# Rescheduling of the second layer norm, its token transposes and the last two NF4 chunks around the end of attention and the start of the FFN

A Trainium2 kernel in raw Bass, reviewed for correctness before it was run.

## The reference

~~~python
import numpy as np
import jax
import jax.numpy as jnp
def _softmax(x, axis=-1):
    return jax.nn.softmax(x, axis=axis)
def _gelu(x):
    return jax.nn.gelu(x, approximate=True)
def _silu(x):
    return jax.nn.silu(x)
def _sigmoid(x):
    return jax.nn.sigmoid(x)
def _layernorm(x, axis=-1, eps=1e-05):
    m = jnp.mean(x, axis=axis, keepdims=True)
    v = jnp.var(x, axis=axis, keepdims=True)
    return (x - m) / jnp.sqrt(v + eps)
def _scatter_add(tgt, idx, src, axis=0):
    return tgt.at[idx].add(src)
def _segment_sum(src, seg, n):
    return jax.ops.segment_sum(src, seg, n)
kernel_name = 'mk_xattn_ffn_d1_seqx_r8_18c863'
def setup_inputs(seed: int=0):
    np.random.seed(seed)
    _w = jnp.asarray
    def _rec_inputs():
        import jax
        import jax.numpy as jnp
        _rk = jax.random.key(seed)
        x = 7.22e-05 + 1 * jax.random.normal(jax.random.fold_in(_rk, 1), (8, 128, 512), jnp.float32)
        _lenS = 128 - jax.random.randint(jax.random.fold_in(_rk, 7), (8,), 0, max(1, 128 // 4) + 1, jnp.int32)
        _lenS2 = 128 - jax.random.randint(jax.random.fold_in(_rk, 8), (8,), 0, max(1, 128 // 4) + 1, jnp.int32)
        _ctx_4096P = jax.random.normal(jax.random.fold_in(_rk, 11), (8, 16, 512), jnp.float32)
        _ctx_4096c = jax.random.dirichlet(jax.random.fold_in(_rk, 511), 0.3 * jnp.ones((16,), jnp.float32), (8, 128))
        _ctx_4096t = jnp.einsum('bsk,bkd->bsd', _ctx_4096c, _ctx_4096P)
        _ctx_4096t = _ctx_4096t * jax.lax.rsqrt(jnp.mean(jnp.square(_ctx_4096t)) + 1e-12) * 0.953939
        ctx_4096 = 4.13588e-05 + 0.999923 * (_ctx_4096t + 0.3 * jax.random.normal(jax.random.fold_in(_rk, 611), (8, 128, 512), jnp.float32))
        _validS = jnp.arange(128)[None, :] < _lenS[:, None]
        _validS2 = jnp.arange(128)[None, :] < _lenS2[:, None]
        _causal = jnp.tril(jnp.ones((128, 128), dtype=bool))
        mask_1x1xSxS2_bk0 = jnp.logical_not(jnp.broadcast_to(_validS2[0:1, None, None, :], (1, 1, 128, 128)))
        return (x, ctx_4096, mask_1x1xSxS2_bk0)
    x, ctx_4096, mask_1x1xSxS2_bk0 = _rec_inputs()
    def _L0_xattn_setup():
        import jax, jax.numpy as jnp
        import numpy as np
        B, T, D_MODEL = (1, 256, 512)
        NUM_Q_HEADS, NUM_KV_HEADS, KEY_SIZE = (32, 8, 128)
        ATTN_MULT = 0.08838834764831845
        MAX_ATTN_VAL = 30.0
        def rotate_half(x):
            x1, x2 = jnp.split(x, 2, axis=-1)
            return jnp.concatenate((-x2, x1), axis=-1)
        def apply_rope(x):
            b, t, h, d = x.shape
            exponents = jnp.arange(0, d, 2, dtype=jnp.float32)
            inv_freq = 1.0 / 10000.0 ** (exponents / d)
            pos = jnp.arange(t, dtype=jnp.float32)
            phase = pos[:, None] * inv_freq[None, :]
            phase = jnp.tile(phase, (1, 2))[None, :, None, :]
            return (x * jnp.cos(phase) + rotate_half(x) * jnp.sin(phase)).astype(x.dtype)
        key = jax.random.key(seed)
        ks = jax.random.split(key, 8)
        query = jax.random.normal(ks[0], (B, T, D_MODEL), dtype=jnp.float32)
        kk = jax.random.normal(ks[1], (B, T, D_MODEL), dtype=jnp.float32)
        vv = jax.random.normal(ks[2], (B, T, D_MODEL), dtype=jnp.float32)
        mask = jnp.tril(jnp.ones((T, T), dtype=bool))[None, None, :, :]
        s = 0.02
        Wq = jax.random.normal(ks[3], (D_MODEL, NUM_Q_HEADS * KEY_SIZE), dtype=jnp.float32) * s
        Wk = jax.random.normal(ks[4], (D_MODEL, NUM_KV_HEADS * KEY_SIZE), dtype=jnp.float32) * s
        Wv = jax.random.normal(ks[5], (D_MODEL, NUM_KV_HEADS * KEY_SIZE), dtype=jnp.float32) * s
        Wo = jax.random.normal(ks[6], (NUM_Q_HEADS * KEY_SIZE, D_MODEL), dtype=jnp.float32) * s
        return {'query': query, 'key': kk, 'value': vv, 'mask': mask, 'Wq': Wq, 'Wk': Wk, 'Wv': Wv, 'Wo': Wo}
    _L0_xattn_all = _L0_xattn_setup()
    _L0_xattn_in = {k: v for k, v in _L0_xattn_all.items() if k in ('Wq', 'Wk', 'Wv', 'Wo')}
    del _L0_xattn_all
    def _L0_ffn_setup():
        import jax, jax.numpy as jnp
        import numpy as np
        NF4_CODE = jnp.array([-1.0, -0.6961928009986877, -0.5250730514526367, -0.39491748809814453, -0.28444138169288635, -0.18477343022823334, -0.09105003625154495, 0.0, 0.07958029955625534, 0.16093020141124725, 0.24611230194568634, 0.33791524171829224, 0.44070982933044434, 0.5626170039176941, 0.7229568362236023, 1.0], dtype=jnp.float32)
        BLOCKSIZE = 64
        def nf4_quant_dequant(w):
            shape = w.shape
            flat = w.reshape(-1, BLOCKSIZE)
            absmax = jnp.max(jnp.abs(flat), axis=1, keepdims=True)
            normalized = flat / jnp.where(absmax == 0, 1.0, absmax)
            bounds = (NF4_CODE[:-1] + NF4_CODE[1:]) * 0.5
            idx = jnp.searchsorted(bounds, normalized)
            return (NF4_CODE[idx] * absmax).reshape(shape)
        key = jax.random.key(seed)
        k1, k2, k3, kx = jax.random.split(key, 4)
        D, H = (512, 1376)
        scale = 0.02
        w1 = jax.random.normal(k1, (H, D), jnp.float32) * scale
        w2 = jax.random.normal(k2, (H, D), jnp.float32) * scale
        w3 = jax.random.normal(k3, (D, H), jnp.float32) * scale
        x = jax.random.normal(kx, (2, 256, D), jnp.float32)
        return {'x': x, 'w1': w1, 'w2': w2, 'w3': w3}
    _L0_ffn_all = _L0_ffn_setup()
    _L0_ffn_in = {k: v for k, v in _L0_ffn_all.items() if k in ('w1', 'w2', 'w3')}
    del _L0_ffn_all
    return {'x': x, 'ctx_4096': ctx_4096, 'mask_1x1xSxS2_bk0': mask_1x1xSxS2_bk0, 'L0_xattn_Wq': _L0_xattn_in['Wq'], 'L0_xattn_Wk': _L0_xattn_in['Wk'], 'L0_xattn_Wv': _L0_xattn_in['Wv'], 'L0_xattn_Wo': _L0_xattn_in['Wo'], 'L0_ffn_w1': _L0_ffn_in['w1'], 'L0_ffn_w2': _L0_ffn_in['w2'], 'L0_ffn_w3': _L0_ffn_in['w3']}
def reference(x, ctx_4096, mask_1x1xSxS2_bk0, L0_xattn_Wq, L0_xattn_Wk, L0_xattn_Wv, L0_xattn_Wo, L0_ffn_w1, L0_ffn_w2, L0_ffn_w3):
    import jax
    import jax.numpy as jnp
    def _L0_xattn_ref(query, key, value, mask, Wq, Wk, Wv, Wo):
        import jax, jax.numpy as jnp
        import numpy as np
        B, T, D_MODEL = (1, 256, 512)
        NUM_Q_HEADS, NUM_KV_HEADS, KEY_SIZE = (32, 8, 128)
        ATTN_MULT = 0.08838834764831845
        MAX_ATTN_VAL = 30.0
        def rotate_half(x):
            x1, x2 = jnp.split(x, 2, axis=-1)
            return jnp.concatenate((-x2, x1), axis=-1)
        def apply_rope(x):
            b, t, h, d = x.shape
            exponents = jnp.arange(0, d, 2, dtype=jnp.float32)
            inv_freq = 1.0 / 10000.0 ** (exponents / d)
            pos = jnp.arange(t, dtype=jnp.float32)
            phase = pos[:, None] * inv_freq[None, :]
            phase = jnp.tile(phase, (1, 2))[None, :, None, :]
            return (x * jnp.cos(phase) + rotate_half(x) * jnp.sin(phase)).astype(x.dtype)
        b, t, _ = query.shape
        d = KEY_SIZE
        h, kv_h = (NUM_Q_HEADS, NUM_KV_HEADS)
        g = h // kv_h
        q = (query @ Wq).reshape(b, t, h, d)
        k = (key @ Wk).reshape(b, t, kv_h, d)
        v = (value @ Wv).reshape(b, t, kv_h, d)
        q = apply_rope(q)
        k = apply_rope(k)
        q = q.reshape(b, t, kv_h, g, d)
        logits = jnp.einsum('btkgd,bTkd->bkgtT', q, k).astype(jnp.float32)
        logits = logits * ATTN_MULT
        logits = MAX_ATTN_VAL * jnp.tanh(logits / MAX_ATTN_VAL)
        m = mask[:, :, None, :, :]
        logits = jnp.where(m, logits, -1e+30)
        weights = jax.nn.softmax(logits, axis=-1).astype(query.dtype)
        attn = jnp.einsum('bkgtT,bTkd->btkgd', weights, v)
        attn = attn.reshape(b, t, h * d)
        return attn @ Wo
    def _L0_ffn_ref(x, w1, w2, w3):
        import jax, jax.numpy as jnp
        import numpy as np
        NF4_CODE = jnp.array([-1.0, -0.6961928009986877, -0.5250730514526367, -0.39491748809814453, -0.28444138169288635, -0.18477343022823334, -0.09105003625154495, 0.0, 0.07958029955625534, 0.16093020141124725, 0.24611230194568634, 0.33791524171829224, 0.44070982933044434, 0.5626170039176941, 0.7229568362236023, 1.0], dtype=jnp.float32)
        BLOCKSIZE = 64
        def nf4_quant_dequant(w):
            shape = w.shape
            flat = w.reshape(-1, BLOCKSIZE)
            absmax = jnp.max(jnp.abs(flat), axis=1, keepdims=True)
            normalized = flat / jnp.where(absmax == 0, 1.0, absmax)
            bounds = (NF4_CODE[:-1] + NF4_CODE[1:]) * 0.5
            idx = jnp.searchsorted(bounds, normalized)
            return (NF4_CODE[idx] * absmax).reshape(shape)
        dq1 = nf4_quant_dequant(w1)
        dq2 = nf4_quant_dequant(w2)
        dq3 = nf4_quant_dequant(w3)
        gate = jnp.einsum('bsd,hd->bsh', x, dq1)
        up = jnp.einsum('bsd,hd->bsh', x, dq2)
        h = jax.nn.silu(gate) * up
        return jnp.einsum('bsh,dh->bsd', h, dq3)
    x = x + _L0_xattn_ref(_layernorm(x, axis=-1), ctx_4096, ctx_4096, mask_1x1xSxS2_bk0, L0_xattn_Wq, L0_xattn_Wk, L0_xattn_Wv, L0_xattn_Wo)
    x = x + _L0_ffn_ref(_layernorm(x, axis=-1), L0_ffn_w1, L0_ffn_w2, L0_ffn_w3)
    return x
_drawn_inputs = setup_inputs
def setup_inputs(seed=0):
    import zlib
    import numpy as np
    out = dict(_drawn_inputs(seed))
    spreads = {}
    factors = {}
    for name, (base, spread) in spreads.items():
        noise = np.random.default_rng([zlib.crc32(name.encode()), seed]).standard_normal(out[name].shape)
        drawn = base * np.exp(spread * noise) if base else spread * noise
        out[name] = jnp.asarray(drawn.astype(out[name].dtype))
    for name, factor in factors.items():
        out[name] = (out[name] * factor).astype(out[name].dtype)
    return out
~~~

## The kernel before

This version passed the check below.

Parts that the change does not touch are left out, as marked.

~~~python
import numpy as np
import concourse.bass as bass
import concourse.mybir as mybir
B, S, D = 8, 128, 512
TOK = B * S
KT = D // 128
NKV, G, DH = 8, 4, 128
NQ = NKV * G
HID = 1376
HT = -(-HID // 128)
HLAST = HID - 128 * (HT - 1)
BLK = 64
NFW = 11 * D
CH = 22 * BLK
NCHUNK = 3 * NFW // CH
MULT, CAP = 0.08838834764831845, 30.0
EPS = 1e-5
NF4_CODE = [-1.0, -0.6961928009986877, -0.5250730514526367, -0.39491748809814453, -0.28444138169288635,
            -0.18477343022823334, -0.09105003625154495, 0.0, 0.07958029955625534, 0.16093020141124725,
            0.24611230194568634, 0.33791524171829224, 0.44070982933044434, 0.5626170039176941,
            0.7229568362236023, 1.0]
def nf4_constants():
# ... lines 23 to 33 left out
def build(nc, x_d, ctx_t, wk_d, wv_d, wq_d, wo_d, nf_first, nf_rest, mask_t, table_d, out_d):
    from contextlib import ExitStack
    f32, f32r, u8 = mybir.dt.float32, mybir.dt.float32r, mybir.dt.uint8
    ALU, ACT, AX = mybir.AluOpType, mybir.ActivationFunctionType, mybir.AxisListType
    BOUNDS, STEPS = nf4_constants()
    ctx = ExitStack()
    with ctx:
        def sem(name):
            return ctx.enter_context(nc.semaphore(name))
        def sb(name, shape, dt=f32, where=ctx):
            return where.enter_context(nc.sbuf_tensor(name, shape, dt))
# ... lines 45 to 105 left out
        ks_d = nc.dram_tensor("ks_scratch", (NKV, 2, 128, 512), f32, kind="Internal").ap()
        vs_d = nc.dram_tensor("vs_scratch", (NKV, 2, 128, B // 2, DH), f32, kind="Internal").ap()
        dq12 = nc.dram_tensor("dq12_scratch", (128, 2 * NFW), f32, kind="Internal").ap()
        dq3 = nc.dram_tensor("dq3_scratch", (128, NFW), f32, kind="Internal").ap()
        bank = [ctx.enter_context(nc.psum_tensor(f"bank{i}", [128, 512], f32)) for i in range(5)]
        avp = ctx.enter_context(nc.psum_tensor("avp", [128, 2, 512], f32))
        trp = ctx.enter_context(nc.psum_tensor("trp", [128, 512], f32))
# ... lines 113 to 143 left out
        def steps_of_heads(eng, step):
            step(0, True, False)
            with eng.Fori(1, NKV - 1) as kv:
                step(kv, False, False)
            step(NKV - 1, False, True)
        NK = 16
        WQ0, WO0 = 24, 28
        NF_STEPS = 20
        def split(eng, n):
            if isinstance(n, int) and n <= WO0:
                wait(eng, piece_lo, (n + 1) // 2)
                wait(eng, piece_lo_dve, n // 2)
            else:
                eng.wait_ge(piece_lo, n - WO0 // 2)
        def source(n):
            if 4 <= n < 12:
                return early[:, n - 4, :], early_in[n - 4], 16
            return stage[:, n % 4, :], piece_in[n % 4], 16 * (1 if n < 4 else n // 4 - 1)
        def parts(n):
            k, c = n % 4, n // 4
            if c in (0, 2):
                return cth[:, k, c * 256:c * 256 + 512], ctl[:, k, c * 256:c * 256 + 512]
            if c < 6:
                i = {1: 0, 3: 1, 4: 0, 5: 1}[c]
                return wch[i][:, k, :], wcl[i][:, k, :]
            return wqh[:, k, :, :].rearrange("p k n -> p (k n)"), wql[:, k, :, :].rearrange("p k n -> p (k n)")
        STAGED = 20
        UNITS = [(0, 0), (1, 0), (0, 1), (1, 1)] + [(t, half) for t in range(2, HT) for half in range(2)]
        def units_of(t):
            return UNITS.index((t, 1)) + 1
        def nf_init(v):
            return range(15 * (v - 7) // 9, 15 * (v - 6) // 9) if v >= 7 else range(0)
        def nf_ffn(n):
            return range(15 * (n % 8) // 8, 15 * (n % 8 + 1) // 8)
        def nf_head(b):
            return {0: [], 7: [12, 13, 14]}.get(b, [2 * b - 2, 2 * b - 1])
        def wt_bank(n):
            return prj2[n % 2] if n < 2 else trg[n % 2]
        def xt_bank(b):
            return prj[b % 2][:, :] if b < 4 else avp[:, b % 2, :]
        @block.sync
        def _(sp):
            def piece(n, src, slot):
                split(sp, n - 3)
                sp.dma_start(stage[:, slot, :], src).then_inc(piece_in[slot], 16)
            def first_piece(n):
                table, back = [(ctx_t, 0), (wk_d, 4), (ctx_t, 4), (wk_d, 8), (wv_d, 16), (wv_d, 16), (wq_d, WQ0)][n // 4]
                if n >= 12:
                    split(sp, n - 3 if n >= 16 else n - 11)
                dst, arrived, _ = source(n)
                sp.dma_start(dst, table[n - back]).then_inc(arrived, 16)
            def nf_load(src, c):
                wait(sp, nf_above, 15 * c)
                sp.dma_start(nfv[:, :], src).then_inc(nf_in, 16)
            def nf_store(dst, c):
                wait(sp, nf_step, NF_STEPS * c + NF_STEPS)
                sp.dma_start(dst, nfa[:, :]).then_inc(nf_out, 16)
            def k_store(u):
                wait(sp, roped, u + 1)
# ... lines 203 to 240 left out
            def head(kv, first, last):
# ... lines 242 to 254 left out
                if last:
                    wait(sp, nf_out, 16 * 7)
                    for n in range(4):
                        weights_in(n)
                nf_load(nf_first[:, 3 * CH:4 * CH] if last else nf_rest[:, bass.ds(kv * CH, CH)], kv + 3)
                nf_store(dq12[:, bass.ds(kv * CH, CH)], kv + 2)
            def weights_in(n):
                if n < 4:
                    split(sp, 8 * NKV + 24)
                wait(sp, wt_done, n - 3)
                col = (n % 2) * NFW + (n // 2) * D
                sp.dma_start(stage[:, n % 4, :], dq12[:, col:col + D]).then_inc(piece_in[n % 4], 16)
            nf_load(nf_first[:, 2 * CH:3 * CH], 2)
            steps_of_heads(sp, head)
            wait(sp, nf_out, 16 * 10)
            for n in range(4, 2 * HT):
                if n == 12:
                    nf_store(dq3[:, 2 * CH:3 * CH], 10)
                    nf_load(nf_first[:, 4 * CH:5 * CH], 11)
                if n == 20:
                    nf_store(dq3[:, 3 * CH:4 * CH], 11)
                weights_in(n)
            wait(sp, nf_out, 16 * 12)
            w3v = dq3[:, 0:4 * HID].rearrange("p (i h) -> p i h", i=4)
            for n in range(HT):
                m = 2 * HT + n
                cols = 128 if n < HT - 1 else HLAST
                wait(sp, wt_done, m - 3)
                sp.dma_start(stage[:, m % 4, :].rearrange("p (i h) -> p i h", i=4)[:, :, 0:cols],
                             w3v[:, :, n * 128:n * 128 + cols]).then_inc(piece_in[m % 4], 16)
            for b in range(B):
                wait(sp, final_done, b + 1)
# ... lines 287 to 289 left out
        def _(pe):
            def three(out, pairs):
                n = len(pairs)
                for i, (wh, wl, mh, ml) in enumerate(pairs):
                    nc.tensor.matmul(out, wh, mh, start=i == 0, stop=False)
                    nc.tensor.matmul(out, wh, ml, start=False, stop=False)
                    last = nc.tensor.matmul(out, wl, mh, start=False, stop=i == n - 1)
                return last
            def transpose4(out, src, p=128):
                for i in range(4):
                    last = nc.tensor.transpose(out[0:p, i * 128:(i + 1) * 128], src(i), tab[:, 2, :])
                return last
            def q_unit(ru, g, half):
                wait(pe, cos_done, ru - 1)
# ... lines 304 to 318 left out
            for u in range(NK):
# ... lines 320 to 330 left out
                if 6 <= u < 14:
# ... lines 332 to 334 left out
                    if i == 0:
                        pe.wait_ge(masks, 2)
                        pe.wait_ge(tab_in, 16)
                    transpose4(trp, lambda k: nrm[:, i % 2, k * 128:(k + 1) * 128]).then_inc(xt_done, 1)
            for v in range(16):
                c, b = v // B, v % B
# ... lines 341 to 350 left out
            def head(kv, first, last):
                for b in range(B):
# ... lines 353 to 365 left out
                    if s in (0, 3):
                        for n in range(2):
                            slot = 2 + n if s == 0 else n
                            unit = j - 2 + n if s == 0 else j - 3 + n
                            if s == 0 and not prev:
                                continue
                            if s == 3 and h == 0 and n == 0:
                                split(pe, 8 * kv + WO0 + 4)
                            pe.wait_ge(at_lo, unit + 1)
                            wait(pe, y_done, unit - 1)
                            if n == 0:
                                out_mm(slot, range(G)).then_inc(out_done, 1)
                            else:
                                out_mm(slot, range(3))
                        if s == 0 and not prev:
                            pending = None
                        else:
                            pending = slot
                    else:
                        pending = None
                        if not (last and h == 1):
                            for n in range(2):
                                g = 2 * (s - 1) + n
                                if h == 1:
                                    split(pe, 8 * kv + 33 + g)
                                q_unit(8 * kv + NK + 4 * h + 4 + g, g, 1 - h)
                        elif s == 1:
                            weight_transposes(0)
                            weight_transposes(1)
                        else:
                            for i in range(4):
                                token_transposes(i)
                    pe.wait_ge(weights_done, j + 1)
                    if s == 0:
                        pe.wait_ge(v_in[h], 16 * kv + 16)
                    wait(pe, an_done, j)
                    for g in range(G):
                        av = nc.tensor.matmul(avp[:, g // 2, (g % 2) * (DH + 1):(g % 2 + 1) * (DH + 1)],
                                              eb[:, b % 2, g * 128:(g + 1) * 128], vcur[:, b, :],
                                              start=True, stop=True)
                    av.then_inc(av_done, 1)
                    if pending is not None:
                        out_mm(pending, range(3, G)).then_inc(out_done, 1)
            def weight_transposes(n):
                pe.wait_ge(piece_in[n % 4], 16 * (STAGED + n // 4 + 1))
                if n < 2:
                    pe.wait_ge(y_done, NKV * B - 4)
                elif n == 2:
                    pe.wait_ge(at_lo, NKV * B)
                elif n == 3:
                    pe.wait_ge(tanh_done, NKV * B)
                else:
                    pe.wait_ge(wt_lo, n - 1)
                transpose4(wt_bank(n), lambda k: stage[:, n % 4, k * 128:(k + 1) * 128]).then_inc(wt_done, 1)
            def token_transposes(b):
                pe.wait_ge(xn_done, B + b + 1)
                if b < 2:
                    pe.wait_ge(cos_done, NK + 4 * 2 * NKV)
                elif b == 4:
                    pe.wait_ge(an_done, NKV * B)
                if b in (2, 3, 6, 7):
                    pe.wait_ge(xt_lo, B + b - 1)
                transpose4(xt_bank(b), lambda k: sw[:, b % 2, k * 128:(k + 1) * 128]).then_inc(xt_done, 1)
            steps_of_heads(pe, head)
            n_steps = NKV * B
            pe.wait_ge(an_done, n_steps)
            pe.wait_ge(at_lo, n_steps - 1)
            transpose4(trp, lambda g: nrm[:, 1, g * 128:(g + 1) * 128]).then_inc(at_done, 1)
            def last_out(unit):
                pe.wait_ge(at_lo, unit + 1)
                pe.wait_ge(y_done, unit - 1)
                out_mm(unit % 4, range(G)).then_inc(out_done, 1)
            def hidden(n, w):
                t, half = UNITS[n]
                cs = slice(half * 512, (half + 1) * 512)
                if w == 0:
# ... lines 442 to 444 left out
                    wait(pe, h_done, n - 1)
                return three((prj, prj2)[w][n % 2][:, :],
                             [(wgh[:, t % 2, w, k, :], wgl[:, t % 2, w, k, :], xh[:, k, cs], xl[:, k, cs])
                              for k in range(KT)])
            last_out(n_steps - 2)
            hidden(0, 0)
            weight_transposes(2)
            weight_transposes(3)
            last_out(n_steps - 1)
            pe.wait_ge(y_done, n_steps - 1)
            hidden(0, 1).then_inc(gate_done, 1)
            hidden(1, 0)
            pe.wait_ge(y_done, n_steps)
            hidden(1, 1).then_inc(gate_done, 1)
            for b in range(4, B):
                token_transposes(b)
            for n in range(2, len(UNITS)):
                t, half = UNITS[n]
                if n == 3:
                    weight_transposes(4)
                    weight_transposes(5)
                if n > 3 and half == 0 and t < HT - 1:
                    weight_transposes(2 * t + 2)
                    weight_transposes(2 * t + 3)
                hidden(n, 0)
                hidden(n, 1).then_inc(gate_done, 1)
            def w3_transposes(n):
                m = 2 * HT + n
                p = 128 if n < HT - 1 else HLAST
                pe.wait_ge(piece_in[m % 4], 16 * (STAGED + m // 4 + 1))
                wait(pe, wt_lo, m - 1)
                transpose4(trg[m % 2], lambda i: stage[:, m % 4, i * 128:i * 128 + p], p).then_inc(wt_done, 1)
            def down(b, n, o):
                p = 128 if n < HT - 1 else HLAST
                ah, al = hh[0:p, n, b * 128:(b + 1) * 128], hl[0:p, n, b * 128:(b + 1) * 128]
                nc.tensor.matmul(o, ah, w3h[0:p, n, :], start=n == 0, stop=False)
                nc.tensor.matmul(o, ah, w3l[0:p, n, :], start=False, stop=False)
                return nc.tensor.matmul(o, al, w3h[0:p, n, :], start=False, stop=n == HT - 1)
            outs = [prj[0], prj[1], prj2[0], prj2[1]]
            w3_transposes(0)
# ... lines 485 to 501 left out
        def _(act):
            def nf_above_bound(c, i):
                wait(act, nf_step, NF_STEPS * c + (4 if i < 2 else 3 + i))
                nc.scalar.activation(nfp[:, i % 2, :], nfv[:, :], ACT.Sign, bias=bnd[:, i:i + 1])\
                    .then_inc(nf_above, 1)
            def swap(ru, slot):
                act.wait_ge(proj_done, ru + 1)
                wait(act, roped, ru - 1)
                nc.scalar.activation(sw[0:64, slot, :], prj[slot][64:128, :], ACT.Copy)
                nc.scalar.activation(sw[64:128, slot, :], prj[slot][0:64, :], ACT.Copy).then_inc(swapped, 1)
            for u in range(NK):
                swap(u, u % 2)
                if 6 <= u < 14:
                    i = u - 6
                    act.wait_ge(xt_done, i + 1)
                    nc.scalar.activation(xh[:, :, i * 128:(i + 1) * 128],
                                         trp[:, :].rearrange("p (k t) -> p k t", k=KT), ACT.Copy).then_inc(xt_hi, 1)
                if u == 0:
                    act.wait_ge(consts, 3)
                for i in range(10 * u // NK, 10 * (u + 1) // NK):
                    nf_above_bound(0, i)
            for v in range(16):
                act.wait_ge(vproj_done, v + 1)
                wait(act, v_out[v % 4], 16 * (v // 4))
                nc.scalar.activation(vst[:, v % 4, :], prj2[v % 2][:, :], ACT.Copy).then_inc(v_copied, 1)
                if v < 5:
                    nf_above_bound(0, 10 + v)
                for i in nf_init(v):
                    nf_above_bound(1, i)
            for g in range(G):
                swap(NK + g, g % 2)
            def head(kv, first, last):
                for b in range(B):
# ... lines 535 to 539 left out
                    nc.scalar.activation(eb[:, b % 2, :], eb[:, b % 2, :], ACT.Exp, scale=CAP).then_inc(exp_done, 1)
                    if not (first and b == 0):
                        act.wait_ge(at_done, j)
                        wait(act, out_done, j - 4)
                        nc.scalar.activation(ath[:, (b + 3) % 4, :], trp[:, :], ACT.Copy).then_inc(at_hi, 1)
                    for i in nf_head(b)[0:1]:
                        nf_above_bound(kv + 2, i)
                    if s in (1, 2) and not (last and h == 1):
                        swap(8 * kv + NK + 4 * h + 4 + 2 * (s - 1), 0)
                    for i in nf_head(b)[1:]:
                        nf_above_bound(kv + 2, i)
                    if s in (1, 2) and not (last and h == 1):
                        swap(8 * kv + NK + 4 * h + 5 + 2 * (s - 1), 1)
                    if last and b == 5:
                        weight_hi(0)
                        weight_hi(1)
                    if last and b == 6:
                        for i in range(4):
                            token_hi(i)
            def weight_hi(n):
                act.wait_ge(wt_done, n + 1)
                if n >= 4:
                    act.wait_ge(gate_done, units_of(n // 2 - 2))
                nc.scalar.activation(wgh[:, n // 2 % 2, n % 2, :, :],
                                     wt_bank(n)[:, :].rearrange("p (k h) -> p k h", k=KT), ACT.Copy).then_inc(wt_hi, 1)
            def token_hi(b):
                act.wait_ge(xt_done, B + b + 1)
                nc.scalar.activation(xh[:, :, b * 128:(b + 1) * 128],
                                     xt_bank(b).rearrange("p (k t) -> p k t", k=KT), ACT.Copy).then_inc(xt_hi, 1)
            def silu(n):
                act.wait_ge(gate_done, n + 1)
                wait(act, h_done, n - 1)
                nc.scalar.activation(sg[:, n % 2, :], prj[n % 2][:, :], ACT.Silu).then_inc(silu_done, 1)
            steps_of_heads(act, head)
            n_steps = NKV * B
            act.wait_ge(at_done, n_steps)
            act.wait_ge(out_done, n_steps - 4)
            nc.scalar.activation(ath[:, 3, :], trp[:, :], ACT.Copy).then_inc(at_hi, 1)
            weight_hi(2)
            weight_hi(3)
            for n in range(len(UNITS)):
                t, half = UNITS[n]
                if n == 2:
                    for b in range(4, B):
                        token_hi(b)
                if n == 3:
                    weight_hi(4)
                    weight_hi(5)
                if n > 3 and half == 0 and t < HT - 1:
                    weight_hi(2 * t + 2)
                    weight_hi(2 * t + 3)
                silu(n)
                if n < 16:
                    for i in nf_ffn(n):
                        nf_above_bound(10 + n // 8, i)
            for n in range(HT):
                m = 2 * HT + n
                p = 128 if n < HT - 1 else HLAST
                act.wait_ge(wt_done, m + 1)
                if n == 0:
                    act.wait_ge(gate_done, 2 * HT)
                nc.scalar.activation(w3h[0:p, n, :].rearrange("h (a r q) -> h a q r", a=2, q=2),
                                     trg[m % 2][0:p, :].rearrange("h (a q r) -> h a q r", a=2, q=2), ACT.Copy)\
                    .then_inc(wt_hi, 1)
        @block.vector
        def _(dve):
            def as_f32(ap):
                return ap.bitcast(f32)
            def batches(table):
                return table.rearrange("p (o t) -> p o t", o=1).to_broadcast([128, 4, S])
            def blocks(ap):
                return ap.rearrange("p (b e) -> p b e", e=BLK)
            def spread(ap):
                return ap.rearrange("p (b o) -> p b o", o=1).to_broadcast([128, CH // BLK, BLK])
            def nf(c, i):
                if i == 0:
                    dve.wait_ge(nf_in, 16 * c + 16)
                if i > 0 or not isinstance(c, int) or c > 0:
                    dve.wait_ge(nf_step, NF_STEPS * c + i)
                if i == 0:
                    op = nc.vector.tensor_reduce(nfm[:, :], blocks(nfv[:, :]), axis=AX.X, op=ALU.max,
                                                 apply_absolute_value=True)
                elif i == 1:
                    op = nc.vector.scalar_tensor_tensor(nfg[:, :], nfm[:, :], 0.0, nfm[:, :], ALU.is_equal, ALU.add)
                elif i == 2:
                    op = nc.vector.reciprocal(nfr[:, :], nfg[:, :])
                elif i == 3:
                    op = nc.vector.tensor_tensor(blocks(nfv[:, :]), blocks(nfv[:, :]), spread(nfr[:, :]), ALU.mult)
# ... lines 628 to 677 left out
            nc.vector.tensor_tensor(sinq[:, :], tab[:, 1, :], keep[:, :], ALU.mult).then_inc(masks, 1)
            def ln_stats(k, tokens):
                for b in tokens:
                    last = nc.vector.bn_stats(stat[:, b, :], y[:, b, :])
# ... lines 682 to 697 left out
                dve.wait_ge(ln_step, 6 * k + 6)
            def normalise(b, to):
                nc.vector.tensor_scalar(to[:, b % 2, :], y[:, b, :], mv[:, b, 0:1], rstd[:, b:b + 1],
                                        ALU.subtract, ALU.mult).then_inc(xn_done, 1)
            def token_lo(b, round, src):
                dve.wait_ge(xt_hi, 8 * round + b + 1)
                ts = slice(b * 128, (b + 1) * 128)
# ... lines 705 to 708 left out
            for u in range(NK):
# ... lines 710 to 717 left out
                if 6 <= u < 14:
                    i = u - 6
                    token_lo(i, 0, trp[:, :])
                    if i + 2 < B:
                        dve.wait_ge(xt_done, i + 1)
                        normalise(i + 2, nrm)
                if 8 <= u < 12:
# ... lines 725 to 750 left out
            def head(kv, first, last):
                for b in range(B):
# ... lines 753 to 758 left out
                    for n in range(2):
                        if b in (1, 2):
# ... lines 761 to 765 left out
                            piece(g, 2 * kv + 6, woh[:, g, :])
                        if b in (3, 4) and not last:
                            g = 2 * (b - 3) + n
                            if g == 0:
                                dve.wait_ge(proj_done, 8 * kv + NK + 8)
                            piece(g, 2 * kv + 7, wqh[:, g, :, :].rearrange("p k n -> p (k n)"))
                    for i in nf_head(b)[0:1]:
                        nf(kv + 2, 4 + i)
                    if b == 0:
                        for i in range(3):
                            nf(kv + 2, i)
                    def project(n):
                        if s in (0, 3):
                            if s == 0 and not prev:
                                return
                            unit = j - 2 + n if s == 0 else j - 3 + n
                            batch = (b - 2 + n) % 8 if s == 0 else b - 3 + n
                            dve.wait_ge(out_done, unit + 1)
                            nc.vector.tensor_tensor(y[:, batch, :], prj2[n][:, :], y[:, batch, :], ALU.add)\
                                .then_inc(y_done, 1)
                        elif not (last and h == 1):
                            g = 2 * (s - 1) + n
                            cos_part(8 * kv + NK + 4 * h + 4 + g, g % 2, qT[:, 1 - h, g, :], cosq[:, :])
                    if last and b == 6:
                        for i in range(4):
                            token_lo(i, 1, xt_bank(i))
                            if i < 2:
                                dve.wait_ge(xt_done, B + i + 1)
                                normalise(i + 2, sw)
                    project(0)
                    dve.wait_ge(av_done, j + 1)
                    nc.vector.reciprocal(rs[:, :].rearrange("p (a c) -> p a c", a=2),
                                         avp[:, :, DH:2 * (DH + 1):DH + 1]).then_inc(recip_done, 1)
                    dve.wait_ge(recip_done, j + 1)
                    nc.vector.tensor_tensor(
                        nrm[:, b % 2, :].rearrange("p (a c d) -> p a c d", a=2, c=2),
                        avp[:, :, 0:2 * (DH + 1)].rearrange("p a (c d) -> p a c d", c=2)[:, :, :, 0:DH],
                        rs[:, :].rearrange("p (a c o) -> p a c o", a=2, c=2).to_broadcast([128, 2, 2, DH]),
                        ALU.mult).then_inc(an_done, 1)
                    for i in nf_head(b)[1:]:
                        nf(kv + 2, 4 + i)
                    project(1)
                    if last and b == 5:
                        weight_lo(0)
                        weight_lo(1)
                        dve.wait_ge(y_done, NKV * B - 4)
                        ln_stats(1, range(4))
                        normalise(0, sw)
                        normalise(1, sw)
            def weight_lo(n):
                dve.wait_ge(wt_hi, n + 1)
                nc.vector.tensor_tensor(wgl[:, n // 2 % 2, n % 2, :, :],
                                        wt_bank(n)[:, :].rearrange("p (k h) -> p k h", k=KT),
                                        as_f32(wgh[:, n // 2 % 2, n % 2, :, :]), ALU.subtract).then_inc(wt_lo, 1)
            def last_y(unit):
                dve.wait_ge(out_done, unit + 1)
                nc.vector.tensor_tensor(y[:, unit % 8, :], prj2[unit % 2][:, :], y[:, unit % 8, :], ALU.add)\
                    .then_inc(y_done, 1)
            steps_of_heads(dve, head)
            n_steps = NKV * B
            dve.wait_ge(at_hi, n_steps)
            nc.vector.tensor_tensor(atl[:, 3, :], trp[:, :], as_f32(ath[:, 3, :]), ALU.subtract).then_inc(at_lo, 1)
            last_y(n_steps - 2)
            weight_lo(2)
            weight_lo(3)
            last_y(n_steps - 1)
            dve.wait_ge(y_done, n_steps)
            ln_stats(2, range(4, B))
            normalise(4, sw)
            normalise(5, sw)
            def hidden(n):
                t, half = UNITS[n]
                dve.wait_ge(silu_done, n + 1)
                wait(dve, h_lo, n - 1)
                nc.vector.tensor_tensor(hf[:, n % 2, :], prj2[n % 2][:, :], sg[:, n % 2, :], ALU.mult)\
                    .then_inc(h_done, 1)
                dve.wait_ge(h_done, n + 1)
                nc.vector.tensor_copy(hh[:, t, half * 512:(half + 1) * 512], hf[:, n % 2, :]).then_inc(h_hi, 1)
            for n in range(len(UNITS)):
                t, half = UNITS[n]
                if n == 2:
                    for b in range(4, B):
                        token_lo(b, 1, xt_bank(b))
                        if b < 6:
                            dve.wait_ge(xt_done, B + b + 1)
                            normalise(b + 2, sw)
                if n == 3:
                    weight_lo(4)
                    weight_lo(5)
                if n > 3 and half == 0 and t < HT - 1:
                    weight_lo(2 * t + 2)
                    weight_lo(2 * t + 3)
                if n in (0, 8):
                    for i in range(4):
                        nf(10 + n // 8, i)
                hidden(n)
                if n < 16:
                    for i in nf_ffn(n):
                        nf(10 + n // 8, 4 + i)
                    if n % 8 == 7:
                        nf(10 + n // 8, 19)
            for n in range(HT):
                m = 2 * HT + n
                p = 128 if n < HT - 1 else HLAST
                dve.wait_ge(wt_hi, m + 1)
                nc.vector.tensor_tensor(w3l[0:p, n, :].rearrange("h (a r q) -> h a q r", a=2, q=2),
                                        trg[m % 2][0:p, :].rearrange("h (a q r) -> h a q r", a=2, q=2),
                                        as_f32(w3h[0:p, n, :]).rearrange("h (a r q) -> h a q r", a=2, q=2),
                                        ALU.subtract).then_inc(wt_lo, 1)
            outs = [prj[0], prj[1], prj2[0], prj2[1]]
# ... lines 876 to 879 left out
        def _(pool):
# ... lines 881 to 883 left out
            def flat(ap):
                return ap.rearrange("p k n -> p (k n)")
            def rope(ru, slot, dst, sin):
                pool.wait_ge(swapped, ru + 1)
                part = sw[:, slot, :].rearrange("p (b t) -> p b t", b=4)
                nc.gpsimd.tensor_tensor(part, part, sin.rearrange("p (o t) -> p o t", o=1).to_broadcast([128, 4, S]),
                                        ALU.mult).then_inc(sin_done, 1)
                pool.wait_ge(cos_done, ru + 1)
                pool.wait_ge(sin_done, ru + 1)
                nc.gpsimd.tensor_tensor(dst, dst, sw[:, slot, :], ALU.add).then_inc(roped, 1)
            def first_low(n):
                pool.wait_ge(piece_hi, n + 1)
                hi, lo = parts(n)
                nc.gpsimd.tensor_tensor(lo, source(n)[0], hi.bitcast(f32), ALU.subtract).then_inc(piece_lo, 1)
            def power(k, tokens):
                pool.wait_ge(ln_var, k + 1)
                bs = slice(tokens[0], tokens[-1] + 1)
                nc.gpsimd.tensor_tensor(guess[:, bs], veps[:, bs], half_neg[:, bs], ALU.pow).then_inc(ln_guess, 1)
            def nf_scale(c, i, what, by):
                pool.wait_ge(nf_step, NF_STEPS * c + i)
                blocks = what[:, :].rearrange("p (b e) -> p b e", e=BLK)
                nc.gpsimd.tensor_tensor(blocks, blocks, by[:, :].rearrange("p (b o) -> p b o", o=1)
                                        .to_broadcast([128, CH // BLK, BLK]), ALU.mult).then_inc(nf_step, 1)
            for n in range(0, 16, 2):
                first_low(n)
            pool.wait_ge(tab_in, 16)
            for u in range(NK):
                rope(u, u % 2, qT[:, u % 8 // 4, u % 4, :], tab[:, 1, :])
                if u == 2:
                    power(0, range(B))
                if u in (8, 10):
                    first_low(u + 8)
# ... lines 916 to 920 left out
            def head(kv, first, last):
                for b in range(B):
# ... lines 923 to 928 left out
                    for n in range(2):
                        if b in (1, 2):
                            g = 2 * (b - 1) + n
                            low(g, woh[:, g, :], wol[:, g, :], 8 * kv + WO0 + g)
                        if b in (3, 4) and not last:
                            g = 2 * (b - 3) + n
                            low(g, flat(wqh[:, g, :, :]), flat(wql[:, g, :, :]), 8 * kv + 32 + g)
                    if s in (1, 2) and not (last and h == 1):
                        for n in range(2):
                            g = 2 * (s - 1) + n
                            rope(8 * kv + NK + 4 * h + 4 + g, g % 2, qT[:, 1 - h, g, :], sinq[:, :])
                    if last and b == 5:
                        power(1, range(4))
                    if b == 0:
                        nf_scale(kv + 2, 3, nfv, nfr)
                nf_scale(kv + 2, 19, nfa, nfm)
            steps_of_heads(pool, head)
            power(2, range(4, B))
            for n, (t, half) in enumerate(UNITS):
                cs = slice(half * 512, (half + 1) * 512)
                pool.wait_ge(h_hi, n + 1)
                nc.gpsimd.tensor_tensor(hl[:, t, cs], hf[:, n % 2, :], hh[:, t, cs].bitcast(f32), ALU.subtract)\
                    .then_inc(h_lo, 1)
def kernel(x, ctx_4096, mask_1x1xSxS2_bk0, L0_xattn_Wq, L0_xattn_Wk, L0_xattn_Wv, L0_xattn_Wo,
           L0_ffn_w1, L0_ffn_w2, L0_ffn_w3):
    import concourse.bacc as bacc
    from concourse.bass_utils import run_bass_kernel_spmd
    f = np.ascontiguousarray
    x, ctx_ = np.asarray(x), np.asarray(ctx_4096)
    ct = ctx_.reshape(TOK, D).T.reshape(KT, 128, 2, 512).transpose(2, 0, 1, 3).reshape(8, 128, 512)
    wk = np.asarray(L0_xattn_Wk).reshape(KT, 128, 2, 512).transpose(2, 0, 1, 3).reshape(8, 128, 512)
    wv = np.asarray(L0_xattn_Wv).reshape(KT, 128, 2, 512).transpose(2, 0, 1, 3).reshape(8, 128, 512)
    wq = np.asarray(L0_xattn_Wq).reshape(KT, 128, NQ, 128).transpose(2, 1, 0, 3).reshape(NQ, 128, 512)
# ... lines 962 to 965 left out
    parts.append(np.pad(w3.reshape(2, 128, 2 * HID).transpose(1, 0, 2).reshape(128, 4 * HID),
                        ((0, 0), (0, NFW - 4 * HID))))
    nf = np.split(np.concatenate(parts, axis=1), 12, axis=1)
    nf_first, nf_rest = (np.concatenate([nf[c] for c in cs], axis=1) for cs in ([8, 9, 0, 10, 11], range(1, 8)))
    mask = f(np.asarray(mask_1x1xSxS2_bk0)[0, 0].T)
    inv = (np.float32(1.0) / np.float32(10000.0) ** (np.arange(0, DH, 2, dtype=np.float32) / np.float32(DH))).astype(np.float32)
    phase = np.tile(np.arange(S, dtype=np.float32)[None, :] * inv[:, None], (2, 1)).astype(np.float32)
# ... lines 973 to 975 left out
    arrays = {"x_in": f(x), "ctx_pieces": f(ct), "wk_pieces": f(wk), "wv_pieces": f(wv), "wq_pieces": f(wq),
              "wo_pieces": f(wo), "nf_first": f(nf_first), "nf_rest": f(nf_rest), "mask_t": mask, "tables": table}
    args = [nc.dram_tensor(name, a.shape, mybir.dt.from_np(a.dtype), kind="ExternalInput").ap()
            for name, a in arrays.items()]
    out = nc.dram_tensor("out", (B, S, D), mybir.dt.float32, kind="ExternalOutput").ap()
    build(nc, *args, out)
    r = run_bass_kernel_spmd(nc, [arrays], core_ids=[0])
    return r.results[0]["out"]
~~~

## The change

The change starts the second layer norm earlier, in four pairs of batches instead of two groups of four. Statistics, transposes and high/low splits then overlap the last attention steps and the first FFN units. NF4 chunks 10 and 11 move to units 1–9 and 11–19, with their two block scalings handed from the Vector engine to GpSimd as in the heads. The third pair of weight transposes and the loads and stores of the last chunks are shifted to match.

~~~diff
--- before.py
+++ after.py
@@ -173,9 +173,10 @@
             return UNITS.index((t, 1)) + 1
         def nf_init(v):
             return range(15 * (v - 7) // 9, 15 * (v - 6) // 9) if v >= 7 else range(0)
         def nf_ffn(n):
-            return range(15 * (n % 8) // 8, 15 * (n % 8 + 1) // 8)
+            chunk, m = (10, n - 2) if n < 11 else (11, n - 12)
+            return chunk, range(15 * m // 8, 15 * (m + 1) // 8) if 0 <= m < 8 else []
         def nf_head(b):
             return {0: [], 7: [12, 13, 14]}.get(b, [2 * b - 2, 2 * b - 1])
         def wt_bank(n):
             return prj2[n % 2] if n < 2 else trg[n % 2]
@@ -267,14 +268,13 @@
             nf_load(nf_first[:, 2 * CH:3 * CH], 2)
             steps_of_heads(sp, head)
             wait(sp, nf_out, 16 * 10)
             for n in range(4, 2 * HT):
-                if n == 12:
+                if n == 16:
+                    nf_load(nf_first[:, 4 * CH:5 * CH], 11)
                     nf_store(dq3[:, 2 * CH:3 * CH], 10)
-                    nf_load(nf_first[:, 4 * CH:5 * CH], 11)
-                if n == 20:
-                    nf_store(dq3[:, 3 * CH:4 * CH], 11)
                 weights_in(n)
+            nf_store(dq3[:, 3 * CH:4 * CH], 11)
             wait(sp, nf_out, 16 * 12)
             w3v = dq3[:, 0:4 * HID].rearrange("p (i h) -> p i h", i=4)
             for n in range(HT):
                 m = 2 * HT + n
@@ -389,13 +389,15 @@
                                 if h == 1:
                                     split(pe, 8 * kv + 33 + g)
                                 q_unit(8 * kv + NK + 4 * h + 4 + g, g, 1 - h)
                         elif s == 1:
+                            token_transposes(0)
+                            token_transposes(1)
                             weight_transposes(0)
                             weight_transposes(1)
                         else:
-                            for i in range(4):
-                                token_transposes(i)
+                            token_transposes(2)
+                            token_transposes(3)
                     pe.wait_ge(weights_done, j + 1)
                     if s == 0:
                         pe.wait_ge(v_in[h], 16 * kv + 16)
                     wait(pe, an_done, j)
@@ -450,20 +452,21 @@
             hidden(0, 0)
             weight_transposes(2)
             weight_transposes(3)
             last_out(n_steps - 1)
+            token_transposes(4)
+            token_transposes(5)
             pe.wait_ge(y_done, n_steps - 1)
             hidden(0, 1).then_inc(gate_done, 1)
             hidden(1, 0)
+            token_transposes(6)
+            token_transposes(7)
             pe.wait_ge(y_done, n_steps)
             hidden(1, 1).then_inc(gate_done, 1)
-            for b in range(4, B):
-                token_transposes(b)
+            weight_transposes(4)
+            weight_transposes(5)
             for n in range(2, len(UNITS)):
                 t, half = UNITS[n]
-                if n == 3:
-                    weight_transposes(4)
-                    weight_transposes(5)
                 if n > 3 and half == 0 and t < HT - 1:
                     weight_transposes(2 * t + 2)
                     weight_transposes(2 * t + 3)
                 hidden(n, 0)
@@ -550,13 +553,15 @@
                         nf_above_bound(kv + 2, i)
                     if s in (1, 2) and not (last and h == 1):
                         swap(8 * kv + NK + 4 * h + 5 + 2 * (s - 1), 1)
                     if last and b == 5:
+                        token_hi(0)
+                        token_hi(1)
                         weight_hi(0)
                         weight_hi(1)
                     if last and b == 6:
-                        for i in range(4):
-                            token_hi(i)
+                        token_hi(2)
+                        token_hi(3)
             def weight_hi(n):
                 act.wait_ge(wt_done, n + 1)
                 if n >= 4:
                     act.wait_ge(gate_done, units_of(n // 2 - 2))
@@ -576,23 +581,25 @@
             act.wait_ge(out_done, n_steps - 4)
             nc.scalar.activation(ath[:, 3, :], trp[:, :], ACT.Copy).then_inc(at_hi, 1)
             weight_hi(2)
             weight_hi(3)
+            token_hi(4)
+            token_hi(5)
             for n in range(len(UNITS)):
                 t, half = UNITS[n]
-                if n == 2:
-                    for b in range(4, B):
-                        token_hi(b)
+                if n == 1:
+                    token_hi(6)
+                    token_hi(7)
                 if n == 3:
                     weight_hi(4)
                     weight_hi(5)
                 if n > 3 and half == 0 and t < HT - 1:
                     weight_hi(2 * t + 2)
                     weight_hi(2 * t + 3)
                 silu(n)
-                if n < 16:
-                    for i in nf_ffn(n):
-                        nf_above_bound(10 + n // 8, i)
+                chunk, bounds = nf_ffn(n)
+                for i in bounds:
+                    nf_above_bound(chunk, i)
             for n in range(HT):
                 m = 2 * HT + n
                 p = 128 if n < HT - 1 else HLAST
                 act.wait_ge(wt_done, m + 1)
@@ -785,14 +792,22 @@
                                 .then_inc(y_done, 1)
                         elif not (last and h == 1):
                             g = 2 * (s - 1) + n
                             cos_part(8 * kv + NK + 4 * h + 4 + g, g % 2, qT[:, 1 - h, g, :], cosq[:, :])
+                    if last and b == 4:
+                        ln_stats(1, range(0, 2))
+                        normalise(0, sw)
+                        normalise(1, sw)
+                    if last and b == 5:
+                        dve.wait_ge(y_done, NKV * B - 4)
+                        ln_stats(2, range(2, 4))
+                        for i in range(2):
+                            token_lo(i, 1, xt_bank(i))
+                            dve.wait_ge(xt_done, B + i + 1)
+                            normalise(i + 2, sw)
                     if last and b == 6:
-                        for i in range(4):
-                            token_lo(i, 1, xt_bank(i))
-                            if i < 2:
-                                dve.wait_ge(xt_done, B + i + 1)
-                                normalise(i + 2, sw)
+                        token_lo(2, 1, xt_bank(2))
+                        token_lo(3, 1, xt_bank(3))
                     project(0)
                     dve.wait_ge(av_done, j + 1)
                     nc.vector.reciprocal(rs[:, :].rearrange("p (a c) -> p a c", a=2),
                                          avp[:, :, DH:2 * (DH + 1):DH + 1]).then_inc(recip_done, 1)
@@ -807,12 +822,8 @@
                     project(1)
                     if last and b == 5:
                         weight_lo(0)
                         weight_lo(1)
-                        dve.wait_ge(y_done, NKV * B - 4)
-                        ln_stats(1, range(4))
-                        normalise(0, sw)
-                        normalise(1, sw)
             def weight_lo(n):
                 dve.wait_ge(wt_hi, n + 1)
                 nc.vector.tensor_tensor(wgl[:, n // 2 % 2, n % 2, :, :],
                                         wt_bank(n)[:, :].rearrange("p (k h) -> p k h", k=KT),
@@ -825,15 +836,19 @@
             n_steps = NKV * B
             dve.wait_ge(at_hi, n_steps)
             nc.vector.tensor_tensor(atl[:, 3, :], trp[:, :], as_f32(ath[:, 3, :]), ALU.subtract).then_inc(at_lo, 1)
             last_y(n_steps - 2)
+            ln_stats(3, range(4, 6))
+            normalise(4, sw)
+            normalise(5, sw)
             weight_lo(2)
             weight_lo(3)
             last_y(n_steps - 1)
             dve.wait_ge(y_done, n_steps)
-            ln_stats(2, range(4, B))
-            normalise(4, sw)
-            normalise(5, sw)
+            ln_stats(4, range(6, B))
+            for b in range(4, 6):
+                token_lo(b, 1, xt_bank(b))
+                normalise(b + 2, sw)
             def hidden(n):
                 t, half = UNITS[n]
                 dve.wait_ge(silu_done, n + 1)
                 wait(dve, h_lo, n - 1)
@@ -842,29 +857,24 @@
                 dve.wait_ge(h_done, n + 1)
                 nc.vector.tensor_copy(hh[:, t, half * 512:(half + 1) * 512], hf[:, n % 2, :]).then_inc(h_hi, 1)
             for n in range(len(UNITS)):
                 t, half = UNITS[n]
-                if n == 2:
-                    for b in range(4, B):
-                        token_lo(b, 1, xt_bank(b))
-                        if b < 6:
-                            dve.wait_ge(xt_done, B + b + 1)
-                            normalise(b + 2, sw)
+                if n == 1:
+                    token_lo(6, 1, xt_bank(6))
+                    token_lo(7, 1, xt_bank(7))
                 if n == 3:
                     weight_lo(4)
                     weight_lo(5)
                 if n > 3 and half == 0 and t < HT - 1:
                     weight_lo(2 * t + 2)
                     weight_lo(2 * t + 3)
-                if n in (0, 8):
-                    for i in range(4):
-                        nf(10 + n // 8, i)
                 hidden(n)
-                if n < 16:
-                    for i in nf_ffn(n):
-                        nf(10 + n // 8, 4 + i)
-                    if n % 8 == 7:
-                        nf(10 + n // 8, 19)
+                if n in (1, 11):
+                    for i in range(3):
+                        nf(10 + n // 11, i)
+                chunk, bounds = nf_ffn(n)
+                for i in bounds:
+                    nf(chunk, 4 + i)
             for n in range(HT):
                 m = 2 * HT + n
                 p = 128 if n < HT - 1 else HLAST
                 dve.wait_ge(wt_hi, m + 1)
@@ -936,20 +946,27 @@
                     if s in (1, 2) and not (last and h == 1):
                         for n in range(2):
                             g = 2 * (s - 1) + n
                             rope(8 * kv + NK + 4 * h + 4 + g, g % 2, qT[:, 1 - h, g, :], sinq[:, :])
+                    if last and b == 4:
+                        power(1, range(0, 2))
                     if last and b == 5:
-                        power(1, range(4))
+                        power(2, range(2, 4))
                     if b == 0:
                         nf_scale(kv + 2, 3, nfv, nfr)
                 nf_scale(kv + 2, 19, nfa, nfm)
             steps_of_heads(pool, head)
-            power(2, range(4, B))
+            power(3, range(4, 6))
+            power(4, range(6, B))
             for n, (t, half) in enumerate(UNITS):
                 cs = slice(half * 512, (half + 1) * 512)
                 pool.wait_ge(h_hi, n + 1)
                 nc.gpsimd.tensor_tensor(hl[:, t, cs], hf[:, n % 2, :], hh[:, t, cs].bitcast(f32), ALU.subtract)\
                     .then_inc(h_lo, 1)
+                if n in (1, 11):
+                    nf_scale(10 + n // 11, 3, nfv, nfr)
+                if n in (9, 19):
+                    nf_scale(10 + n // 19, 19, nfa, nfm)
 def kernel(x, ctx_4096, mask_1x1xSxS2_bk0, L0_xattn_Wq, L0_xattn_Wk, L0_xattn_Wv, L0_xattn_Wo,
            L0_ffn_w1, L0_ffn_w2, L0_ffn_w3):
     import concourse.bacc as bacc
     from concourse.bass_utils import run_bass_kernel_spmd
~~~

## The check

The check is the build for the chip, then a run in the instruction-level simulator with its race detector on. The run must end, and the outputs must be finite and agree with the reference within bounds. The ways it can end:

A. it passes
B. a data race: two accesses to the same memory (SBUF, PSUM or DRAM) that nothing orders, a PSUM bank conflict among them
C. a semaphore race: a wait that different increments can meet, or an increment or clear that is not ordered with a wait and can change what the wait sees
D. deadlock or hang: instructions wait on each other for ever, whether the build finds the cycle, the simulator stops, or the run times out
E. NaN or inf turns up in an output or on the way
F. wrong values: finite, but they differ from the reference by more than the check allows
G. a read of memory that was never written or still holds another tile's data, or an access out of bounds
H. the build refuses the kernel: no space, an operand or instruction that the hardware rules do not allow, or a check of the builder such as low-precision accumulation
I. the chip stops the program with an error

## The review, before the run

**NF4 counts.** `nf_ffn` gives chunk 10 to n=2..9 and chunk 11 to n=12..19. The eight ranges cover bounds 0..14 exactly once. Per chunk DVE takes steps 0–2 and 4–18, and Pool takes 3 and 19, so `nf_step` still grows by 20. Pool waits 203/219 and 223/239. DVE's `nf(11, 0)` waits 220, so `nfm` is not overwritten before step 19 has read it. Safe.

**SP order.** At n=16 the load of chunk 11 waits `nf_above` 165, which ACT reaches at unit 9. Unit 9 needs transposes only up to 11, and their pieces are already loaded. The store of chunk 10 waits 220, reached by Pool at unit 9. PE first needs piece 16 at unit 14. The store of chunk 11 waits 240 at unit 19, and weights up to 21 are already requested by then. No cycle.

**Token chain inside the last head.**
- DVE at b=4 gives `xn_done` 9 and 10.
- PE at b=5 transposes tokens 0 and 1 before the weights. ACT copies in the same order, and DVE's `token_lo` waits `xt_hi` 9 and 10.
- PE at b=6 waits `xt_lo` 9 and 10 before reusing `prj`.
- Pool's `power(1)` and `power(2)` sit in steps 4 and 5, matching `ln_var` 2 and 3.

No deadlock found.

**Tail.** Tokens 4 and 5 go to `avp` after `an_done` 64. Tokens 6 and 7 wait `xt_lo` 13 and 14. `normalise(b + 2, sw)` lost its explicit `xt_done` wait, but `token_lo` waits `xt_hi`, which ACT raises only after `xt_done`. Weight transposes 4 and 5 wait `wt_lo` 3 and 4, so their banks are free.

**`sw` at b=4.** The last ropes use slots 0 and 1. Logits of step 60 need those ropes, and `at_hi` 60 follows those logits, so the overwrite should be ordered. The waits themselves are in omitted lines.

**`y` before the statistics: least trust.** The old code had `dve.wait_ge(y_done, NKV * B - 4)` before `ln_stats(1, range(4))`. The new `if last and b == 4: ln_stats(1, range(0, 2))` has no `y_done` wait. The visible start of `ln_stats` goes straight to `bn_stats(stat[:, b, :], y[:, b, :])`.

Batches 0 and 1 are units 56 and 57, added by `project(0)` and `project(1)` at b=3. `project(0)` precedes the write that raises `an_done` to 60. PE's transpose, ACT's `at_hi` and DVE's next wait carry that order back, so y[0] is covered.

`project(1)` comes after the `an_done` write and after the last `nf` of that step, so none of those counts includes it. Only `y_done` 58 does, of the counts raised by the end of that step. Between it and the `bn_stats` on y[1] DVE should wait only for `at_hi` 60, `nf_step` 190 and `nf_above`. All of these can be met before `project(1)` completes. PE's own `wait(pe, y_done, unit - 1)` of step 60 comes later in PE's order than the `at_done` transpose.

The same gap returns in the tail. `ln_stats(3, range(4, 6))` follows `last_y(n_steps - 2)`, which waits `out_done` 63. PE waited only `y_done` 61 for that output, which covers y[4]. y[5] is unit 61 and needs `y_done` 62, which nothing waits for before that read.

Both pairs are a Vector write followed by a Vector read. The Trainium skill's VectorE page says the engine's drain does not make a same-engine read after write safe; a semaphore does. It also says one intervening op hides the hazard on the chip, so values would probably be right. The kernel keeps `recip_done`, `sin_done` and `ln_step` for same-engine waits, and at b=5 retains the `y_done` wait for the same pattern. A detector that orders by semaphores should report y[1] first. The remaining doubt is whether it accepts program order across several Vector instructions, or whether an omitted line carries the order.

**Numerics.** Same arithmetic per token; the NF4 multiply moves engine but uses the heads' form.

Chances: A 30, B 59, C 3, D 3, E 1, F 2, G 1, H 1, I 0.
Forecast: B.

## The result

The version failed with a data race.

~~~text
RaceCondition: Single-core race (core 0)
READ(y) without proper synchronization with prior op WRITE(y) which is DVE instruction #655, but this READ is only synchronized with DVE instructions through #654.
Prior Instruction I-4795 : DVE TensorTensor wait:S[out_done]>=58 out=[dt.float32@y_set+512:[[4096, 128], [1, 512]]] in=[dt.float32@bank3_set:[[512, 128], [1, 512]], dt.float32@y_set+512:[[4096, 128], [1, 512]]] op=AluOpType.add  update:S[y_done]++1
Current Instruction I-4802 : DVE BNStats out=[dt.float32@stat_set+6:[[48, 128], [1, 6]]] in=[dt.float32@y_set+512:[[4096, 128], [1, 512]]]  update:S[ln_step]++1
Prior Instruction Traceback:
  File
~~~

## The repair

A later version passed the same check. Against the failing version:

~~~diff
--- before.py
+++ after.py
@@ -788,18 +788,19 @@
                             unit = j - 2 + n if s == 0 else j - 3 + n
                             batch = (b - 2 + n) % 8 if s == 0 else b - 3 + n
                             dve.wait_ge(out_done, unit + 1)
                             nc.vector.tensor_tensor(y[:, batch, :], prj2[n][:, :], y[:, batch, :], ALU.add)\
                                 .then_inc(y_done, 1)
                         elif not (last and h == 1):
                             g = 2 * (s - 1) + n
                             cos_part(8 * kv + NK + 4 * h + 4 + g, g % 2, qT[:, 1 - h, g, :], cosq[:, :])
                     if last and b == 4:
+                        dve.wait_ge(y_done, NKV * B - 6)
                         ln_stats(1, range(0, 2))
                         normalise(0, sw)
                         normalise(1, sw)
                     if last and b == 5:
                         dve.wait_ge(y_done, NKV * B - 4)
                         ln_stats(2, range(2, 4))
                         for i in range(2):
                             token_lo(i, 1, xt_bank(i))
                             dve.wait_ge(xt_done, B + i + 1)
@@ -831,18 +832,19 @@
             def last_y(unit):
                 dve.wait_ge(out_done, unit + 1)
                 nc.vector.tensor_tensor(y[:, unit % 8, :], prj2[unit % 2][:, :], y[:, unit % 8, :], ALU.add)\
                     .then_inc(y_done, 1)
             steps_of_heads(dve, head)
             n_steps = NKV * B
             dve.wait_ge(at_hi, n_steps)
             nc.vector.tensor_tensor(atl[:, 3, :], trp[:, :], as_f32(ath[:, 3, :]), ALU.subtract).then_inc(at_lo, 1)
             last_y(n_steps - 2)
+            dve.wait_ge(y_done, n_steps - 1)
             ln_stats(3, range(4, 6))
             normalise(4, sw)
             normalise(5, sw)
             weight_lo(2)
             weight_lo(3)
             last_y(n_steps - 1)
             dve.wait_ge(y_done, n_steps)
             ln_stats(4, range(6, B))
             for b in range(4, 6):
~~~

## Which parts matter

Each of these was run through the same check:

- only the part of the repair at lines 797 to 797 (from `ln_stats(1, range(0, 2))`) of the failing version: failed with a data race, as before
- only the part of the repair at lines 840 to 840 (from `ln_stats(3, range(4, 6))`) of the failing version: failed with a data race, as before

## Why

**The fault.** The old code guarded both reads of `y` by the second layer norm. `dve.wait_ge(y_done, NKV * B - 4)` stood before `ln_stats(1, range(4))`, and `dve.wait_ge(y_done, n_steps)` stood before `ln_stats(2, range(4, B))`. The change cut each group into two pairs. Each wait stayed with the later pair, and the earlier pair was hoisted in front of it with no wait of its own.

**The reported read.** The prior op waits `out_done` at 58, so its unit is 57. It writes `y_set+512`, which is `y[:, 1, :]`. In the last head (kv = 7) that is `project(1)` at b = 3: j = 59, s = 3, and `j - 3 + n` with n = 1 gives 57. Its update raises `y_done` to 58.

At b = 4, `ln_stats(1, range(0, 2))` reads batches 0 and 1. The reported `BNStats` on batch 1 carries no wait in the message.

The last earlier Vector wait that reaches near unit 57 lies in `nf`. `nf_head(4)[0:1]` is bound 6, so `nf(9, 10)` waits `nf_step` at 20 * 9 + 10 = 190. That count is met by `nf(9, 9)`, which comes from `nf_head(3)[1:]` and stands directly before `project(1)` in the Vector stream. This fits "only synchronized with DVE instructions through #654", with #655 being `project(1)`. `project(0)`, which writes batch 0, comes earlier in that stream, so batch 0 is covered.

**The second place.** Batches 4 and 5 are units 60 and 61, added at b = 7 (j = 63). `ln_stats(3, range(4, 6))` comes after three Vector steps, and none of their waits covers unit 61:
- The wait for `at_hi` 64 goes back through `at_done` to `an_done` 64. The write that raises it comes before `project(1)`.
- `last_y(n_steps - 2)` waits `out_done` 63. For that output PE waited `y_done` at unit - 1 = 61, which reaches unit 60 only.
- The subtraction into `atl` adds no further wait.

Unit 61 needs `y_done` 62, so batch 5 is read unordered.

**The repair.** `dve.wait_ge(y_done, NKV * B - 6)` waits for 58, exactly through unit 57. `dve.wait_ge(y_done, n_steps - 1)` waits for 63, one more than batch 5 needs. A wait for 62 would cover units 60 and 61 by the same count (not run).

Both lines cure the fault, because the read now waits for the completion of the write it depends on. Neither can block, since the awaited increments belong to earlier Vector instructions.

The runs of single parts show that both lines are needed: with either one alone the check still ends in a data race. With only the first wait added, the remaining race must lie at the place the second wait covers.

**Not involved.** The move of NF4 chunks 10 and 11, the new order of token and weight transposes, the SP loads and stores and the dropped `xt_done` wait all stand unchanged in the version that passed.

**Not settled.** The messages of the two partial runs are not printed. That the second race is on batch 5 rests on the counts above.

## On a chip

The Trainium skill's page "VectorE: DVE Perf Modes" says a read after a write on the same engine is not made safe by the drain, and that a semaphore or one intervening Vector instruction removed the stale reads it measured. Here other Vector instructions stand between write and read at both places (an `nf` step and the batch 0 statistics at b = 4; the `atl` subtraction, `last_y` and the batch 4 statistics in the tail), so right values are likely. That rests on the skill page and the code, with no chip run shown.

## The review in hindsight

The forecast of B was right and named the reported pair: `project(1)` at b = 3 against the statistics of y[1]. The deciding step was to list which semaphore waits the Vector engine passes between the two and to notice that "none of those counts includes it. Only `y_done` 58 does". The figure of `nf_step` 190 is the edge that ends just before the write, in agreement with the tool's #654. The review also found the second place, y[5] after `last_y(n_steps - 2)`, and the partial runs bear out that a second race was there.

The doubt left open, whether the detector "accepts program order across several Vector instructions", is answered by the result for this read after a write: it does not.

One step took the longer way. y[0] was closed through PE, ACT and `at_hi`, partly over omitted lines. The wait for `nf_step` 190 covers it already, because `nf(9, 9)` follows `project(0)` in the Vector stream.

## What to carry to other kernels

When a group guarded by one wait is split and part of it is moved earlier, give each part its own count: find the last producer of what it reads and check that some wait before it includes that increment. Program order on the Vector engine alone did not order this read after its write for the race detector, even with other Vector instructions in between; a wait that a later Vector instruction's increment meets did cover the earlier write (batch 0). When the same split is made in several places, check each one; here fixing either place alone still failed.
